# A change to a kernel

A Trainium2 kernel in raw Bass. Each change is traced through the code before it is run; then its result is given, and at the end why.

## The inputs

The reference program's inputs, by name, type and shape:

~~~text
L0_attn_x: float32 [8, 1024, 256]
L0_attn_w_qkva: float32 [768, 256]
L0_attn_gamma: float32 [256]
L0_ffn_router_w: float32 [256, 8]
L0_ffn_w0_kernel: float32 [8, 256, 1368]
L0_ffn_w1_kernel: float32 [8, 256, 1368]
L0_ffn_wo_kernel: float32 [8, 1368, 256]
~~~

## The kernel

This version passes the check below. Parts that the changes do not touch are left out, as marked.

~~~python
from contextlib import ExitStack
import numpy as np
import concourse.bass as bass
from concourse import mybir
F32 = mybir.dt.float32
F32R = mybir.dt.float32r
BF16 = mybir.dt.bfloat16
I32 = mybir.dt.int32
ALU = mybir.AluOpType
ACT = mybir.ActivationFunctionType
AXX = mybir.AxisListType.X
P = 128
PREPARE = 6
LN_EPS = 1e-5
NORM_MIN = 1e-12
FREE_SCATTER = 2
FREE_MUL = 2
# ... lines 18 to 40 stand in the diff
    def begin(self, turn, done=0):
        self.turn, self.n = turn, done
    def link(self, instruction):
        self.n += 1
        instruction.then_inc(self.sem, 1)
        wait(self.eng, self.sem, self.turn, self.per, self.n)
    def end(self):
        assert self.n == self.per, (self.n, self.per)
def lines(ap):
    return ap.rearrange("p (i q c) -> p q i c", q=4, c=4)
def build(nc, x_in, w_qkva, gamma_in, router_in, w0_in, w1_in, wo_in, out):
    G, S, D = x_in.shape
    E, _, H = w0_in.shape
    CAP = (2 * S // E + 3) // 4 * 4
    KD = D // P
    TILES = S // P
    HT = TILES // 2
    T = HT * P
    NCH = 3 * D // P
    HC = -(-H // P)
    HLAST = H - (HC - 1) * P
    ROW = D + 4
    GT1, GT2, EX1, TOK = D, D + 1, D + 2, D + 3
    ESLOTS = G * CAP
    NSLOT = E * ESLOTS
    FT = ESLOTS // T
    FJ = T // P
    BATCH = 2
    NTOK = G * S
    WCOL = 2 * KD * P + D
# ... lines 71 to 81 stand in the diff
        def sem(name):
            return ctx.enter_context(nc.semaphore(name))
        ROWS2 = 2 * FJ * ROW
        xring = sb("xring", [P, 2 * XG + ROWS2])
        assert ROWS2 >= XG
        rows = sb("rows", [P, 2, TILES, ROW])
        xn = sb("xn", [P, HT, D])
        def ahead(name):
            sb(name + "_lead", [P, P - AHEAD - 4])
            tile = sb(name, [P, 2 * KD * T + 8], F32R)[:, 4:4 + 2 * KD * T]
            sb(name + "_tail", [P, AHEAD - 4])
            return tile.rearrange("p (b k t) -> p b k t", b=2, k=KD)
        xThi = ahead("xThi")
        xTlo = ahead("xTlo")
        wThi = sb("wThi", [P, KD, 3 * D], F32R)
        wTlo = sb("wTlo", [P, KD, 3 * D], F32R)
        sig = sb("sig", [P, KD, T])
# ... lines 99 to 105 stand in the diff
        stage = sb("stage", [P, STAGES, WCOL])
        hhi = sb("hhi", [P, 3, T], F32R)
        hlo = sb("hlo", [P, 3, T], F32R)
        ident = sb("ident", [P, P])
        before = sb("before", [P, P], BF16)
        ones = sb("ones", [P, P], BF16)
        router = sb("router", [P, KD, E])
        gamma = sb("gamma", [P, KD])
        halves = sb("halves", [P, 2, 2, HT])
        rank = sb("rank", [P, E])
# ... lines 116 to 133 left out
        dl = sb("dl", [P, TILES, E])
        ex = sb("ex", [P, TILES, E])
        sm = sb("sm", [P, TILES])
        rs = sb("rs", [P, TILES])
        raw = sb("raw", [P, TILES, E])
        eq = sb("eq", [P, TILES, E])
        gate = sb("gate", [P, 2, TILES])
        top = sb("top", [P, 2, TILES])
        mask = sb("mask", [P, 2, TILES, E], BF16)
        cnt1 = sb("cnt1", [P, E])
        pos = sb("pos", [P, 2, TILES, E])
# ... lines 145 to 147 left out
        sloti = sb("sloti", [P, 2, 2, TILES], I32)
        gsel = sb("gsel", [P, 2, FJ])
        gslot = sb("gslot", [P, 2, FJ])
        wraw = rows[:, 0].rearrange("p j c -> p (j c)")[:, 0:NCH * D].rearrange("p (c d) -> p c d", c=NCH)
        rows2 = xring[:, 2 * XG:2 * XG + ROWS2].rearrange("p (b j c) -> p b j c", b=2, j=FJ)
        ysb = xring[:, 0:2 * FJ * D].rearrange("p (b j c) -> p b j c", b=2, j=FJ)
        gel = sig
        hf = y[:, 0]
        bank = [ctx.enter_context(nc.psum_tensor(f"bank{i}", [P, 512], F32)) for i in range(8)]
# ... lines 157 to 159 left out
        lg = bank[7][:, 0:TILES * E]
        cum = bank[7][:, 128:128 + 2 * TILES * E]
        tot = bank[7][:, 384:384 + E]
        up = [bank[2:4], bank[5:7]]
        yb = [bank[4], bank[7]]
        x_loaded = [sem(f"x_loaded{h}") for h in range(2)]
        consts_loaded = sem("consts_loaded")
        wq_loaded = sem("wq_loaded")
        consts_made = sem("consts_made")
# ... lines 169 to 175 stand in the diff
        consts_raw = sem("consts_raw")
        stats_chain1 = sem("stats_chain1")
        fac_chain1 = sem("fac_chain1")
        stats_chain2 = sem("stats_chain2")
        choose_chain = sem("choose_chain")
        place_chain = sem("place_chain")
        gate_chain = sem("gate_chain")
        stats1 = sem("stats1")
# ... lines 184 to 196 left out
        x1_done = sem("x1_done")
# ... lines 198 to 200 left out
        norm2 = sem("norm2")
        x1_stored = [sem(f"x1_stored{h}") for h in range(2)]
# ... lines 203 to 212 left out
        w_staged = [sem(f"w_staged{i}") for i in range(STAGES)]
        w_hi0 = sem("w_hi0")
        w_split0 = sem("w_split0")
        w_hi = sem("w_hi")
        w_split = sem("w_split")
        rows_loaded = [sem(f"rows_loaded{i}") for i in range(2)]
        ft = sem("ft")
        fx_hi = sem("fx_hi")
        fx_lo = sem("fx_lo")
        gate_done = sem("gate_done")
        up0 = sem("up0")
        up1 = sem("up1")
        gelu_done = sem("gelu_done")
        mul_done = sem("mul_done")
        h_hi = sem("h_hi")
        h_lo = sem("h_lo")
        down = sem("down")
# ... lines 230 to 240 stand in the diff
        def pipeline(eng, stage_fn):
# ... lines 242 to 309 stand in the diff
            sync.dma_start(gamma[:, :], gamma_in.rearrange("(k p) -> p k", p=P),
                           allow_slow_non_contiguous=True).then_inc(consts_loaded, 16)
            sync.dma_start(router[:, :, :], router_in.rearrange("(k p) e -> p k e", p=P)).then_inc(consts_loaded, 16)
            sync.dma_start(wraw, w_qkva.rearrange("(c p) d -> p c d", p=P)).then_inc(wq_loaded, 16)
# ... lines 314 to 323 stand in the diff
            empty_slots(Turn(0), batches)
            first_weights(STAGES, STAGES + 2)
            empty_slots(Turn(1), batches[0:2])
            first_weights(STAGES + 2, 2 * STAGES)
# ... lines 328 to 336 stand in the diff
            first_weights(2 * STAGES, HC)
            for m in range(1, FT - 1):
                step(Turn(m * 2))
                slots_are_empty(Turn(m))
                empty_slots(Turn(m + 1), batches[0:2])
                step(Turn(m * 2 + 1))
                empty_slots(Turn(m + 1), batches[2:4])
            slots_are_empty(Turn(FT - 1))
# ... lines 345 to 378 stand in the diff
                pool.sem_inc(scatter_done[h], FREE_SCATTER)
            pool.sem_inc(rows_free, FREE_ROWS)
            pool.memset(ident[:, :], 0.0).then_inc(consts_raw, 1)
            pool.memset(before[:, :], 1.0).then_inc(consts_raw, 1)
            pool.wait_ge(consts_raw, 2)
            pool.affine_select(out=ident[:, :], in_=ident[:, :], compare_op=ALU.not_equal, fill=1.0, base=0,
                               pattern=[[-1, P]], channel_multiplier=1)
            pool.affine_select(out=before[:, :], in_=before[:, :], compare_op=ALU.is_gt, fill=0.0, base=0,
                               pattern=[[1, P]], channel_multiplier=-1)
# ... lines 388 to 395 stand in the diff
            pool.iota(dump[:, :], pattern=[[P, 2 * TILES]], base=NSLOT, channel_multiplier=1,
                      allow_small_or_imprecise_dtypes=True)
            pool.iota(tokid[:, :], pattern=[[P, TILES]], base=0, channel_multiplier=1,
                      allow_small_or_imprecise_dtypes=True)
            pool.memset(slotbase[:, :], float(E * ESLOTS))
            pool.memset(expert_no[:, :], 0.0).then_inc(consts_made, 1)
            def first_weights(hc):
                pool.wait_ge(w_hi0, hc + 1)
                pool.tensor_tensor(wlo[:, hc, :], stage[:, hc % STAGES, :], whi[:, hc, :].bitcast(F32),
                                   ALU.subtract).then_inc(w_split0, 1)
            def powers1(g):
                wait(pool, stats1, g, 1, 1)
                flat = [a[:, :, :, :].rearrange("p h k j -> p (h k j)") for a in (pw1, ve1, halves)]
                pool.tensor_tensor(flat[0], flat[1], flat[2], ALU.pow).then_inc(pow1, 1)
            def powers2(g, h):
                wait(pool, stats2, g, 2, h + 1)
                pool.tensor_tensor(sc2[:, h, :], ve2[:, h, :], halves[:, 0, 0, :], ALU.pow).then_inc(pow2, 1)
            def scatter(g, a, b):
                if a == 0:
# ... lines 415 to 421 stand in the diff
                                                bass.IndirectOffsetOnAxis(sloti[:, g.parity, k, t:t + 1], 0),
                                                rows[:, g.parity, t, :], None).then_inc(scattered[t // HT], 16)
            def end_scatter(g, h):
                wait(pool, scattered[h], g, 16 * 2 * HT, 16 * 2 * HT)
# ... lines 426 to 433 stand in the diff
                    scatter(i.plus(-2), 0, HT)
                if S:
                    powers1(i.plus(2))
                if before_last:
                    powers2(i, 0)
                if Dg:
                    scatter(i.plus(-2), HT, HT + 1)
                if B and not before_last:
                    powers2(i, 0)
                if Dg:
                    end_scatter(i.plus(-2), 0)
                    scatter(i.plus(-2), HT + 1, TILES)
                if B:
                    powers2(i, 1)
                for hc in first[len(first) // 2:]:
                    first_weights(hc)
# ... lines 450 to 467 stand in the diff
        def _(act):
            act.sem_inc(y_read, FJ)
            act.wait_ge(consts_loaded, 32)
            def sigmoid(g, h, ch):
                wait(act, a_done, g, 4, 2 * h + ch + 1)
                act.activation(sig[:, ch, :], pa[:, :], ACT.Sigmoid).then_inc(sig_done, 1)
            def normalise1(g, h):
                wait(act, fac1, g, 1, 1)
# ... lines 476 to 480 left out
            def split1(g, h):
                wait(act, t1, g, 2, h + 1)
                for k in range(KD):
                    act.activation(xThi[:, h, k, :], tA[k][:, :], ACT.Copy, scale=gamma[:, k:k + 1]).then_inc(split_hi, 1)
            def normalise2(g, h):
# ... lines 486 to 488 left out
                for j in range(HT):
                    last = act.activation(rows[:, g.parity, h * HT + j, 0:D], xslot(g, h, j), ACT.Identity,
                                          bias=nb2[:, h, j:j + 1], scale=sc2[:, h, j:j + 1])
                last.then_inc(norm2, 1)
            def read_t2(g, h):
                wait(act, t2, g, 2, h + 1)
                wait(act, logits, g, 2, h)
                for k in range(KD):
                    act.activation(x2nT[:, k, :], tC[k][:, :], ACT.Copy).then_inc(x2nT_done, 1)
            def exponent(g):
                wait(act, shifted, g, 1, 1)
                act.activation(ex[:, :, :], dl[:, :, :], ACT.Exp).then_inc(exps, 1)
            def projection_weights():
                act.wait_ge(wq_t, 1)
                for k in range(KD):
                    for a, b in ((0, 512), (512, NCH * P)):
# ... lines 505 to 521 stand in the diff
                    sigmoid(i, 0, 0)
                if B:
                    sigmoid(i, 0, 1)
                if C:
# ... lines 526 to 532 stand in the diff
                if C:
                    read_t2(i.plus(-1), 0)
                if B:
                    sigmoid(i, 1, 0)
                if A:
                    split1(i.plus(1), 0)
                if C:
                    normalise2(i.plus(-1), 1)
# ... lines 541 to 543 left out
                    normalise1(i.plus(1), 1)
                if C:
                    read_t2(i.plus(-1), 1)
                for hc in first[len(first) // 2:]:
                    first_weights(hc)
                if A:
                    split1(i.plus(1), 1)
            pipeline(act, step)
# ... lines 552 to 559 stand in the diff
                    fetch = t == FT - 1 and not last
# ... lines 561 to 584 stand in the diff
        @block.vector
        def _(dve):
            dve.sem_inc(w_split, HC)
            dve.sem_inc(mul_done, FREE_MUL)
            dve.wait_ge(consts_loaded, 32)
            dve.wait_ge(consts_made, 1)
            in_stats1 = Chain(dve, stats_chain1, 4)
            in_fac1 = Chain(dve, fac_chain1, 4)
            in_stats2 = Chain(dve, stats_chain2, 4)
            in_choose = Chain(dve, choose_chain, 14)
            in_place = Chain(dve, place_chain, 9)
# ... lines 596 to 607 stand in the diff
                if h == 1:
                    dve.tensor_scalar(ve1[:, :, 0, :], mv1[:, :, :, 1], LN_EPS, None, ALU.add)
                    dve.tensor_scalar(ve1[:, :, 1, :], mv1[:, :, :, 1], float(D), None, ALU.mult).then_inc(stats1, 1)
            def factors1(g):
                wait(dve, pow1, g, 1, 1)
                in_fac1.begin(g)
                in_fac1.link(dve.tensor_tensor(nrm[:, :, :], pw1[:, :, 0, :], pw1[:, :, 1, :], ALU.mult))
                in_fac1.link(dve.tensor_scalar(rec[:, :, :], nrm[:, :, :], NORM_MIN, None, ALU.max))
                in_fac1.link(dve.reciprocal(rec[:, :, :], rec[:, :, :]))
                in_fac1.link(dve.scalar_tensor_tensor(out=sc1[:, :, :], in0=pw1[:, :, 0, :], scalar=float(D) ** 0.5,
# ... lines 618 to 621 left out
            def split1(g, h):
                for k in range(KD):
# ... lines 624 to 627 left out
            def recurrence(g, h, ch):
# ... lines 629 to 631 left out
                dve.tensor_tensor_scan(y[:, h, ch, :], sig[:, ch, :], pkv[:, :],
                                       0.0 if h == 0 else y[:, 0, ch, T - 1:T], ALU.mult, ALU.add).then_inc(scan_done, 1)
                wait(dve, scan_done, g, 4, n)
                wait(dve, q_done, g, 4, n)
                wait(dve, back, g, 2, h - 1)
                dve.tensor_tensor(z[:, h, ch, :], pq[:, :], y[:, h, ch, :], ALU.mult).then_inc(z_done, 1)
            def residual(g, h):
                wait(dve, back, g, 2, h + 1)
                for m in range(HT // 2):
                    at = xslot(g, h, 2 * m, 2)
                    last = dve.tensor_tensor(at, at, tC[m][:, :], ALU.add)
# ... lines 643 to 654 stand in the diff
                dve.tensor_scalar(ve2[:, h, :], mv2[:, h, :, 1], LN_EPS, None, ALU.add).then_inc(stats2, 1)
            def factors2(g, h):
                wait(dve, pow2, g, 2, h + 1)
                dve.scalar_tensor_tensor(out=nb2[:, h, :], in0=mv2[:, h, :, 0], scalar=-1.0, in1=sc2[:, h, :],
                                         op0=ALU.mult, op1=ALU.mult).then_inc(fac2, 1)
            def over_experts(ap):
                return ap.unsqueeze(2).to_broadcast([P, TILES, E])
            lg3 = lg.rearrange("p (t e) -> p t e", e=E)
            cum4 = cum.rearrange("p (k t e) -> p k t e", k=2, e=E)
            ranks = rank[:, :].unsqueeze(1).to_broadcast([P, TILES, E])
            def shift(g):
                wait(dve, logits, g, 2, 2)
                in_choose.begin(g)
# ... lines 668 to 692 left out
            def place(g):
                wait(dve, counted, g, 1, 1)
                in_place.begin(g)
# ... lines 696 to 698 left out
                link(dve.tensor_tensor(pos[:, 1, :, :], cum4[:, 1],
                                       cnt1[:, :].unsqueeze(1).to_broadcast([P, TILES, E]), ALU.add))
# ... lines 701 to 719 left out
                dve.tensor_scalar(row[:, :, EX1], top[:, 0, :], -1.0, float(E), ALU.mult, ALU.add)
                dve.tensor_copy(row[:, :, TOK].bitcast(I32), tokid[:, :]).then_inc(routed, 1)
                wait(dve, routed, g, 1, 1)
                link(dve.tensor_scalar(slotbase[:, :], slotbase[:, :], float(CAP), None, ALU.add))
                link(dve.tensor_scalar(tokid[:, :], tokid[:, :], float(S), None, ALU.add))
                in_place.end()
            def projection_weights():
                for k in range(KD):
                    for m, (a, b) in enumerate(((0, 512), (512, NCH * P))):
                        dve.wait_ge(wq_hi, 2 * k + m + 1)
                        dve.tensor_tensor(wTlo[:, k, a:b], bank[2 + 2 * k + m][:, 0:b - a],
# ... lines 731 to 752 stand in the diff
                    residual(i.plus(-1), 0)
                if B:
                    split1(i, 1)
                    recurrence(i, 0, 0)
                if C:
                    statistics2(i.plus(-1), 0)
                if Dg:
                    softmax(i.plus(-2))
# ... lines 761 to 767 left out
                    residual(i.plus(-1), 1)
                if Dg:
                    choose(i.plus(-2), 0)
                    choose(i.plus(-2), 1)
                if C:
                    statistics2(i.plus(-1), 1)
                if B:
                    recurrence(i, 1, 0)
# ... lines 776 to 782 stand in the diff
                    place(i.plus(-2))
                if S:
                    statistics1(i.plus(2), 0)
                if B:
                    recurrence(i, 1, 1)
                if S:
# ... lines 789 to 795 stand in the diff
                for t in range(FT):
                    fetch = t == FT - 1 and not last
# ... lines 798 to 816 stand in the diff
                        for hc in range(HC - 3, HC):
                            next_weights(e, hc)
            experts(dve, expert)
        @block.tensor
        def _(pe):
            pe.sem_inc(down, FREE_DOWN)
            pe.wait_ge(consts_made, 1)
            pe.wait_ge(consts_loaded, 32)
            PARTS = ((0, 0), (0, 1), (1, 0))
            def projection(g, h, ch):
# ... lines 827 to 829 left out
                for dst, which, free, done in ((pa, 2, sig_done, a_done), (pkv, 1, scan_done, kv_done),
                                               (pq, 0, z_done, q_done)):
                    wait(pe, free, g, 4, n)
                    cols = slice((which * KD + ch) * P, (which * KD + ch + 1) * P)
                    for m, (wp, xp) in enumerate(PARTS):
                        for k in range(KD):
                            last = pe.matmul(lines(dst[:, :]), (wThi, wTlo)[wp][:, k, cols],
                                             lines((xThi, xTlo)[xp][:, h, k, :]),
                                             start=m == 0 and k == 0, stop=m == 2 and k == KD - 1)
                    last.then_inc(done, 1)
            def transpose1(g, h):
                wait(pe, norm1, g, 2, h + 1)
                wait(pe, split_lo, g, 4, 2 * h)
                for j in range(HT):
                    for k in range(KD):
                        last = pe.transpose(tA[k][:, j * P:(j + 1) * P], xn[:, j, k * P:(k + 1) * P], ident[:, :])
                last.then_inc(t1, 1)
            def transpose_back(g, h):
# ... lines 848 to 850 left out
                else:
                    wait(pe, x1_done, g, 2, 1)
                for j in range(HT):
                    for k in range(KD):
                        at = (j % 2) * D + k * P
                        last = pe.transpose(tC[j // 2][:, at:at + P], z[:, h, k, j * P:(j + 1) * P], ident[:, :])
                last.then_inc(back, 1)
            def transpose2(g, h):
                wait(pe, norm2, g, 2, h + 1)
                if h == 0:
                    wait(pe, x1_done, g, 2, 2)
                else:
                    wait(pe, x2nT_done, g, 4, 2)
                for j in range(HT):
                    for k in range(KD):
                        last = pe.transpose(tC[k][:, j * P:(j + 1) * P], rows[:, g.parity, h * HT + j, k * P:(k + 1) * P], ident[:, :])
                last.then_inc(t2, 1)
            def route(g, h):
                wait(pe, x2nT_done, g, 4, 2 * h + 2)
                wait(pe, shifted if h == 0 else routed, g, 1, 0)
                for j in range(HT):
                    for k in range(KD):
                        at = (h * HT + j) * E
                        last = pe.matmul(lg[:, at:at + E], x2nT[:, k, j * P:(j + 1) * P], router[:, k, :],
                                         start=k == 0, stop=k == KD - 1)
                last.then_inc(logits, 1)
            def count(g):
                wait(pe, masks, g, 1, 1)
                cum4 = cum.rearrange("p (k t e) -> p k t e", k=2, e=E)
                for t in range(TILES):
                    pe.matmul(cum4[:, :, t, :], before[:, :], mask[:, :, t, :], start=True, stop=t == 0)
                    for u in range(t):
                        pe.matmul(cum4[:, :, t, :], ones[:, :], mask[:, :, u, :], start=False, stop=u == t - 1)
                for t in range(TILES):
                    last = pe.matmul(tot, ones[:, :], mask[:, 0, t, :], start=t == 0, stop=t == TILES - 1)
                last.then_inc(counted, 1)
            pe.wait_ge(wq_loaded, 16)
            for k in range(KD):
                for c in range(NCH):
                    last = pe.transpose(bank[2 + 2 * k + c // 4][:, (c % 4) * P:(c % 4 + 1) * P],
                                        wraw[:, c, k * P:(k + 1) * P], ident[:, :])
# ... lines 892 to 905 stand in the diff
                if B:
                    projection(i, 0, 0)
                if C:
                    transpose_back(i.plus(-1), 1)
                if B:
                    projection(i, 0, 1)
                if B:
                    projection(i, 1, 0)
# ... lines 914 to 916 left out
                    transpose1(i.plus(1), 0)
                if C:
                    route(i.plus(-1), 0)
                if Dg:
                    count(i.plus(-2))
                if B:
                    projection(i, 1, 1)
                if C:
# ... lines 925 to 932 stand in the diff
            pe.wait_ge(w_split0, HC)
            pe.wait_ge(z_done, 4 * G)
            pe.wait_ge(x2nT_done, 4 * G)
# ... lines 936 to 946 stand in the diff
                            at = (w * KD + k) * P
                            last = pe.matmul(lines(up[hc % 2][w][:, :]), (whi, wlo)[wp][:, hc, at:at + P],
                                             lines((xThi, xTlo)[xp][:, t % 2, k, :]),
                                             start=m == 0 and k == 0, stop=m == 2 and k == KD - 1)
# ... lines 951 to 959 stand in the diff
                        last = pe.matmul(lines(yb[j // 2][:, (j % 2) * D:(j % 2 + 1) * D]),
                                         (hhi, hlo)[xp][0:n, hc % 3, j * P:(j + 1) * P],
# ... lines 962 to 974 stand in the diff
                        down_chunk(e, t, hc)
            experts(pe, expert)
    return nc
_INS = ["L0_attn_x", "L0_attn_w_qkva", "L0_attn_gamma", "L0_ffn_router_w", "L0_ffn_w0_kernel", "L0_ffn_w1_kernel",
        "L0_ffn_wo_kernel"]
def kernel(**inputs):
    import numpy as _np
    import concourse.bacc as _bacc
# ... lines 983 to 986 left out
    for name in _INS:
        a = _np.ascontiguousarray(inputs[name])
        arrays[f"in_{name}"] = a
        args.append(nc.dram_tensor(f"in_{name}", a.shape, _mybir.dt.from_np(a.dtype), kind="ExternalInput").ap())
    out = nc.dram_tensor("out_0", arrays["in_L0_attn_x"].shape, F32, kind="ExternalOutput").ap()
# ... lines 992 to 994 left out
~~~

## The check

Each version is built for the chip and then run in the instruction-level simulator with its race detector on. The run must end, and the outputs must be finite and agree with the reference within bounds. A version can fail by a data race, a semaphore race, a deadlock, NaN or inf, wrong values, a read of memory that it has not written, or a refusal by the build. The simulator fills memory that was never written with NaN and refuses most reads of bytes that still belong to an earlier tile.

## Change 1, to the kernel above

~~~diff
--- before.py
+++ after.py
@@ -18,23 +18,16 @@
 FREE_DOWN = 3
 FREE_ROWS = 2
 class Turn:
-    def __init__(self, value, least=None):
+    def __init__(self, value):
         self.value = value
-        self.fixed = least is None
-        self.least = value if least is None else least
     def plus(self, n):
-        return Turn(self.value + n, None if self.fixed else self.least + n)
+        return Turn(self.value + n)
     @property
     def parity(self):
-        return self.least % 2
-    def count(self, per, more):
-        return self.value * per + more
+        return self.value % 2
 def wait(eng, sem, turn, per, more):
-    least = turn.least * per + more
-    if turn.fixed and least <= 0:
-        return
-    assert least > 0
-    eng.wait_ge(sem, turn.count(per, more))
+    if turn.value * per + more > 0:
+        eng.wait_ge(sem, turn.value * per + more)
 class Chain:
     def __init__(self, eng, sem, per):
         self.eng, self.sem, self.per = eng, sem, per
@@ -71,11 +64,11 @@
     STAGES = 4
     XSLOTS = 3
     XG = TILES * D
-    LEAD = -(FJ * ROW) % P
+    LEAD = -(2 * FJ * ROW) % P
     AHEAD = 12
     assert (G, KD, TILES, FT, T, FJ) == (8, 2, 8, 4, 512, 4) and E * 16 <= P
     slots = nc.dram_tensor("slots", [NSLOT + 2 * S, ROW], F32, kind="Internal").ap()
-    sums = nc.dram_tensor("sums", [NTOK + T, D], F32, kind="Internal").ap()
+    out_rows = out.rearrange("g s c -> (g s) c")
     with ExitStack() as ctx:
         def sb(name, shape, dt=F32):
             return ctx.enter_context(nc.sbuf_tensor(name, shape, dt))
@@ -99,7 +92,7 @@
         y = sb("y", [P, 2, KD, T])
         z = sb("z", [P, 2, KD, T])
         x2nT = sb("x2nT", [P, KD, T])
-        fill = sb("fill", [P, FJ, ROW])
+        fill = sb("fill", [P, 2, FJ, ROW])
         sb("lead", [P, LEAD])
         whi = sb("whi", [P, HC, WCOL], F32R)
         wlo = sb("wlo", [P, HC, WCOL], F32R)
@@ -169,7 +162,6 @@
         fill_made = sem("fill_made")
         emptied = sem("emptied")
         prefilled = [sem(f"prefilled{i}") for i in range(2)]
-        sums_tail = sem("sums_tail")
         wq_t = sem("wq_t")
         wq_hi = sem("wq_hi")
         wq_lo = sem("wq_lo")
@@ -230,11 +222,8 @@
         y_read = sem("y_read")
         added = sem("added")
         rows_free = sem("rows_free")
-        apart = {eng: sem(f"apart{i}") for i, eng in enumerate((nc.sync, nc.vector, nc.gpsimd))}
-        out_stored = sem("out_stored")
+        rows_done = sem("rows_done")
         block = ctx.enter_context(nc.Block())
-        def stand_apart(eng):
-            eng.sem_inc(apart[eng], 1)
         def xslot(g, h, j, n=1):
             at = (g.value % XSLOTS) * XG + (h * HT + j) * D
             return xring[:, bass.ds(at, n * D)]
@@ -242,68 +231,62 @@
             for i in range(-2, G + 2):
                 stage_fn(Turn(i))
         def live(i, ahead):
-            return True if not i.fixed else 0 <= i.value + ahead < G
+            return 0 <= i.value + ahead < G
         def experts(eng, fn):
             for e in range(E):
-                fn(Turn(e), e == E - 1)
+                fn(e, e == E - 1)
         def weight_loads(sync, e, hc):
             n = P if hc < HC - 1 else HLAST
             c = slice(hc * P, hc * P + n)
             s = hc % STAGES
-            ev = e.value
             for k, w in enumerate((w0_in, w1_in)):
-                src = w[bass.ds(ev, 1), :, c].rearrange("o (k p) h -> p (o k) h", p=P)
+                src = w[bass.ds(e, 1), :, c].rearrange("o (k p) h -> p (o k) h", p=P)
                 dst = stage[:, s, k * KD * P:(k + 1) * KD * P].rearrange("p (k h) -> p k h", k=KD)[:, :, 0:n]
                 sync.dma_start(dst, src).then_inc(w_staged[s], 16)
             sync.dma_start(stage[0:n, s, 2 * KD * P:WCOL],
-                           wo_in[bass.ds(ev, 1), c, :].rearrange("o h m -> h (o m)")).then_inc(w_staged[s], 16)
+                           wo_in[bass.ds(e, 1), c, :].rearrange("o h m -> h (o m)")).then_inc(w_staged[s], 16)
         per_stage = [len(range(s, HC, STAGES)) for s in range(STAGES)]
         first_chunks = {-1: range(0, 2), 0: range(2, 6), 1: range(6, HC)}
         def staged(eng, e, hc):
             s = hc % STAGES
-            wait(eng, w_staged[s], e, 48 * per_stage[s], 48 * (hc // STAGES + 1))
+            eng.wait_ge(w_staged[s], 48 * per_stage[s] * e + 48 * (hc // STAGES + 1))
         def chunk_before(hc):
             return hc - STAGES if hc >= STAGES else max(c for c in range(HC) if c % STAGES == hc) - HC
         @block.sync
         def _(sync):
-            def wait_apart(signal, turn, per, more):
-                wait(sync, signal, turn, per, more)
-                if not turn.fixed:
-                    stand_apart(sync)
             def ring_half(g, h):
                 at = (g.value % XSLOTS) * XG + h * HT * D
                 return xring[:, bass.ds(at, HT * D)].rearrange("p (j c) -> p j c", j=HT)
             def load_x(g, h):
-                if not g.fixed or g.value >= XSLOTS:
-                    wait_apart(x1_stored[h], g, 16, -16 * (XSLOTS - 1))
-                    wait_apart(norm2, g, 2, -2 * XSLOTS + h + 1)
-                wait_apart(x_loaded[h], g, 16, 0)
+                if g.value >= XSLOTS:
+                    wait(sync, x1_stored[h], g, 16, -16 * (XSLOTS - 1))
+                    wait(sync, norm2, g, 2, -2 * XSLOTS + h + 1)
+                wait(sync, x_loaded[h], g, 16, 0)
                 sync.dma_start(
                     ring_half(g, h),
                     x_in[bass.ds(g.value, 1), h * T:(h + 1) * T, :].rearrange("o (j p) c -> p (o j) c", p=P),
                 ).then_inc(x_loaded[h], 16)
             def store_x1(g, h):
-                wait_apart(x1_done, g, 2, h + 1)
-                wait_apart(x1_stored[h], g, 16, 0)
+                wait(sync, x1_done, g, 2, h + 1)
+                wait(sync, x1_stored[h], g, 16, 0)
                 sync.dma_start(
-                    sums[0:NTOK, :].rearrange("(g t) c -> g t c", g=G)[bass.ds(g.value, 1), h * T:(h + 1) * T, :]
-                    .rearrange("o (j p) c -> p (o j) c", p=P),
+                    out[bass.ds(g.value, 1), h * T:(h + 1) * T, :].rearrange("o (j p) c -> p (o j) c", p=P),
                     ring_half(g, h),
                 ).then_inc(x1_stored[h], 16)
             def first_weights(a, b):
                 for hc in range(a, b):
                     sync.wait_ge(w_split0, chunk_before(hc) + 1)
-                    weight_loads(sync, Turn(0), hc)
+                    weight_loads(sync, 0, hc)
             def empty_slots(t, batches):
                 tile_slots = slots[0:NSLOT, :].rearrange("(e t p j) c -> e t p j c", e=E, t=FT, j=FJ)
                 for q in batches:
-                    wait_apart(prefilled[q % 2], t, 16 * E // 2, 16 * BATCH * (q // 2))
+                    wait(sync, prefilled[q % 2], t, 16 * E // 2, 16 * BATCH * (q // 2))
                     for e in range(q * BATCH, (q + 1) * BATCH):
                         sync.dma_start(tile_slots[e, bass.ds(t.value, 1)].rearrange("o p j c -> p (o j) c"),
-                                       fill[:, :, :]).then_inc(prefilled[q % 2], 16)
+                                       fill[:, t.value // 2, :, :]).then_inc(prefilled[q % 2], 16)
             def slots_are_empty(t):
                 for filled in prefilled:
-                    wait_apart(filled, t, 16 * E // 2, 16 * E // 2)
+                    wait(sync, filled, t, 16 * E // 2, 16 * E // 2)
                 sync.sem_inc(emptied, 2)
             load_x(Turn(0), 0)
             load_x(Turn(0), 1)
@@ -314,10 +297,8 @@
             load_x(Turn(1), 0)
             load_x(Turn(1), 1)
             for hc in range(STAGES):
-                weight_loads(sync, Turn(0), hc)
+                weight_loads(sync, 0, hc)
             sync.wait_ge(fill_made, 1)
-            sync.dma_start(sums[NTOK:NTOK + T, :].rearrange("(p j) c -> p j c", p=P),
-                           fill[:, :, 0:D]).then_inc(sums_tail, 16)
             load_x(Turn(2), 0)
             load_x(Turn(2), 1)
             batches = range(E // BATCH)
@@ -328,9 +309,9 @@
             empty_slots(Turn(1), batches[2:4])
             def step(i):
                 for h in range(2):
-                    if not i.fixed or i.value < G + 1:
+                    if i.value < G + 1:
                         store_x1(i.plus(-1), h)
-                    if not i.fixed or i.value + 2 < G:
+                    if i.value + 2 < G:
                         load_x(i.plus(2), h)
             slots_are_empty(Turn(0))
             step(Turn(1))
@@ -345,34 +326,28 @@
             for i in range(G - 2, G + 1):
                 step(Turn(i))
             def load_rows(e, t):
-                wait_apart(rows_free, e, FT, t + 1)
+                sync.wait_ge(rows_free, FT * e + t + 1)
                 for h in range(2):
                     sync.wait_ge(scatter_done[h], 2 * (t + 1) + FREE_SCATTER)
-                src = slots[0:NSLOT, :].rearrange("(e s) c -> e s c", e=E)[bass.ds(e.value, 1), t * T:(t + 1) * T, :]
+                src = slots[0:NSLOT, :].rearrange("(e s) c -> e s c", e=E)[bass.ds(e, 1), t * T:(t + 1) * T, :]
                 sync.dma_start(rows2[:, t % 2], src.rearrange("o (p j) c -> p (o j) c", p=P)).then_inc(
                     rows_loaded[t % 2], 16)
             last_there = G - 1 - (G - 1 - 2) % XSLOTS
             for h in range(2):
                 sync.wait_ge(x1_stored[h], 16 * (last_there + 1))
             sync.wait_ge(norm2, 2 * (last_there + 1))
-            load_rows(Turn(0), 0)
+            load_rows(0, 0)
             sync.wait_ge(w_split0, HC)
             def expert(e, last):
                 for t in range(FT):
                     if t < FT - 1:
                         load_rows(e, t + 1)
                     elif not last:
-                        load_rows(e.plus(1), 0)
+                        load_rows(e + 1, 0)
                         for hc in range(HC):
-                            wait_apart(w_split, e, HC, HC + chunk_before(hc) + 1)
-                            weight_loads(sync, e.plus(1), hc)
-                    if last:
-                        wait_apart(rows_free, e, FT, t + 1 + FREE_ROWS)
-                        a, b = t * NTOK // FT, (t + 1) * NTOK // FT
-                        sync.dma_start(out.rearrange("g s c -> (g s) c")[a:b, :].rearrange("(p j) c -> p (j c)", p=P),
-                                       sums[a:b, :].rearrange("(p j) c -> p (j c)", p=P)).then_inc(out_stored, 16)
+                            sync.wait_ge(w_split, HC * e + HC + chunk_before(hc) + 1)
+                            weight_loads(sync, e + 1, hc)
             experts(sync, expert)
-            sync.wait_ge(out_stored, 16 * FT)
         @block.gpsimd
         def _(pool):
             for h in range(2):
@@ -388,8 +363,9 @@
             pool.memset(halves[:, :, 0, :], -0.5)
             pool.memset(halves[:, :, 1, :], 0.5)
             pool.memset(ones[:, :], 1.0)
-            pool.memset(fill[:, :, 0:TOK], 0.0)
-            pool.iota(fill[:, :, TOK].bitcast(I32), pattern=[[1, FJ]], base=NTOK,
+            pool.memset(fill[:, :, :, 0:TOK], 0.0)
+            pool.iota(fill[:, 0, :, TOK].bitcast(I32), pattern=[[1, FJ]], base=NTOK - T, channel_multiplier=FJ)
+            pool.iota(fill[:, 1, :, TOK].bitcast(I32), pattern=[[1, FJ]], base=0,
                       channel_multiplier=FJ).then_inc(fill_made, 1)
             pool.iota(rank[:, :], pattern=[[-1, E]], base=E, channel_multiplier=0,
                       allow_small_or_imprecise_dtypes=True)
@@ -415,7 +391,6 @@
                     wait(pool, emptied, g, 1, 2 - g.parity)
                     wait(pool, norm2, g, 2, 2)
                     wait(pool, routed, g, 1, 1)
-                    stand_apart(pool)
                 for t in range(a, b):
                     for k in range(2):
                         pool.indirect_dma_start(slots[:, :],
@@ -426,8 +401,8 @@
                 pool.sem_inc(scatter_done[h], 1)
             def step(i):
                 S, B, Dg = (live(i, n) for n in (2, 0, -2))
-                first = first_chunks.get(i.value, ()) if i.fixed else ()
-                before_last = i.fixed and i.value == G - 1
+                first = first_chunks.get(i.value, ())
+                before_last = i.value == G - 1
                 for hc in first[0:len(first) // 2]:
                     first_weights(hc)
                 if Dg:
@@ -450,18 +425,16 @@
                 if Dg:
                     end_scatter(i.plus(-2), 1)
             pipeline(pool, step)
-            pool.wait_ge(sums_tail, 16)
             for h in range(2):
                 pool.wait_ge(x1_stored[h], 16 * G)
             def expert(e, last):
                 for t in range(FT):
-                    wait(pool, y_read, e, FT * FJ, FJ * (t + 1) + FJ)
-                    stand_apart(pool)
                     for j in range(FJ):
+                        pool.wait_ge(y_read, FT * FJ * e + FJ * t + j + 1 + FJ)
                         idx = rows2[:, t % 2, j, TOK:TOK + 1].bitcast(I32)
-                        pool.indirect_dma_start(sums[:, :], bass.IndirectOffsetOnAxis(idx, 0),
+                        pool.indirect_dma_start(out_rows, bass.IndirectOffsetOnAxis(idx, 0),
                                                 ysb[:, t % 2, j, :], None, compute_op=ALU.add).then_inc(added, 16)
-                    wait(pool, added, e, 16 * FJ * FT, 16 * FJ * (t + 1))
+                    pool.wait_ge(added, 16 * FJ * FT * e + 16 * FJ * (t + 1))
                     pool.sem_inc(rows_free, 1)
             experts(pool, expert)
         @block.scalar
@@ -505,17 +478,17 @@
                         act.activation(wThi[:, k, a:b], bank[2 + 2 * k + a // 512][:, 0:b - a],
                                        ACT.Copy).then_inc(wq_hi, 1)
             def first_weights(hc):
-                staged(act, Turn(0), hc)
+                staged(act, 0, hc)
                 act.activation(whi[:, hc, :], stage[:, hc % STAGES, :], ACT.Copy).then_inc(w_hi0, 1)
             def prepare(e, t):
                 for k in range(KD):
-                    wait(act, ft, e, KD * FT, KD * t + k + 1)
+                    act.wait_ge(ft, KD * FT * e + KD * t + k + 1)
                     act.activation(xThi[:, t % 2, k, :], tA[k][:, :], ACT.Copy).then_inc(fx_hi, 1)
             def step(i):
                 A, B, C, Dg = live(i, 1), live(i, 0), live(i, -1), live(i, -2)
-                if i.fixed and i.value == G + 1:
-                    prepare(Turn(0), 0)
-                first = first_chunks.get(i.value, ()) if i.fixed else ()
+                if i.value == G + 1:
+                    prepare(0, 0)
+                first = first_chunks.get(i.value, ())
                 if Dg:
                     exponent(i.plus(-2))
                 if B:
@@ -526,7 +499,7 @@
                     normalise2(i.plus(-1), 0)
                 if A:
                     normalise1(i.plus(1), 0)
-                if i.fixed and i.value == -1:
+                if i.value == -1:
                     projection_weights()
                 for hc in first[0:len(first) // 2]:
                     first_weights(hc)
@@ -552,8 +525,8 @@
             for h in range(2):
                 act.wait_ge(x1_stored[h], 16 * G)
             def next_weights(e, hc):
-                staged(act, e.plus(1), hc)
-                wait(act, down, e, HC * FT, HC * (FT - 1) + hc + 1 + FREE_DOWN)
+                staged(act, e + 1, hc)
+                act.wait_ge(down, HC * FT * e + HC * (FT - 1) + hc + 1 + FREE_DOWN)
                 act.activation(whi[:, hc, :], stage[:, hc % STAGES, :], ACT.Copy).then_inc(w_hi, 1)
             def expert(e, last):
                 for t in range(FT):
@@ -561,24 +534,27 @@
                     for hc in range(HC):
                         n = P if hc < HC - 1 else HLAST
                         c = HC * t + hc
-                        wait(act, up0, e, HC * FT, c + 1)
+                        act.wait_ge(up0, HC * FT * e + c + 1)
                         act.activation(gel[0:n, hc % 2, :], up[hc % 2][0][0:n, :],
                                        ACT.Gelu_apprx_tanh).then_inc(gelu_done, 1)
-                        wait(act, mul_done, e, HC * FT, c + 1 + FREE_MUL)
+                        act.wait_ge(mul_done, HC * FT * e + c + 1 + FREE_MUL)
                         user = c - 3 if hc >= 3 else c - hc - HC + max(q for q in range(HC) if q % 3 == hc)
-                        wait(act, down, e, HC * FT, user + 1 + FREE_DOWN)
+                        act.wait_ge(down, HC * FT * e + user + 1 + FREE_DOWN)
                         act.activation(hhi[0:n, hc % 3, :], hf[0:n, hc % 2, :], ACT.Copy).then_inc(h_hi, 1)
                         if hc == PREPARE and (t < FT - 1 or not last):
-                            prepare(*(e, t + 1) if t < FT - 1 else (e.plus(1), 0))
+                            prepare(*(e, t + 1) if t < FT - 1 else (e + 1, 0))
                         if fetch and hc >= 3:
                             next_weights(e, hc - 3)
                     if fetch:
                         for hc in range(HC - 3, HC):
                             next_weights(e, hc)
-                    wait(act, down, e, HC * FT, HC * (t + 1) + FREE_DOWN)
-                    wait(act, gate_done, e, FT, t + 1)
-                    wait(act, rows_free, e, FT, t + 1)
+                    act.wait_ge(gate_done, FT * e + t + 1)
+                    act.wait_ge(rows_free, FT * e + t + 1)
                     for j in range(FJ):
+                        if j == 0:
+                            act.wait_ge(rows_done, FT * e + t + 1)
+                        elif j == FJ // 2:
+                            act.wait_ge(down, HC * FT * e + HC * (t + 1) + FREE_DOWN)
                         act.activation(ysb[:, t % 2, j, :], yb[j // 2][:, (j % 2) * D:(j % 2 + 1) * D], ACT.Copy,
                                        scale=gslot[:, t % 2, j:j + 1]).then_inc(y_read, 1)
             experts(act, expert)
@@ -596,12 +572,10 @@
             in_gate = Chain(dve, gate_chain, FT + 1)
             def statistics1(g, h):
                 wait(dve, x_loaded[h], g, 16, 16)
-                stand_apart(dve)
                 in_stats1.begin(g, 2 * h)
                 for j in range(HT):
                     last = dve.bn_stats(st1[:, h, j, :], xslot(g, h, j))
                 in_stats1.link(last)
-                stand_apart(dve)
                 for j in range(HT):
                     last = dve.bn_aggr(mv1[:, h, j, :], st1[:, h, j, :])
                 in_stats1.link(last)
@@ -643,12 +617,10 @@
                 last.then_inc(x1_done, 1)
             def statistics2(g, h):
                 wait(dve, x1_done, g, 2, h + 1)
-                stand_apart(dve)
                 in_stats2.begin(g, 2 * h)
                 for j in range(HT):
                     last = dve.bn_stats(st2[:, h, j, :], xslot(g, h, j))
                 in_stats2.link(last)
-                stand_apart(dve)
                 for j in range(HT):
                     last = dve.bn_aggr(mv2[:, h, j, :], st2[:, h, j, :])
                 in_stats2.link(last)
@@ -731,22 +703,22 @@
                                           wThi[:, k, a:b].bitcast(F32), ALU.subtract).then_inc(wq_lo, 1)
             def prepare(e, t):
                 p = t % 2
-                wait(dve, rows_loaded[p], e, 16 * FT // 2, 16 * (t // 2 + 1))
+                dve.wait_ge(rows_loaded[p], 16 * FT // 2 * e + 16 * (t // 2 + 1))
                 dve.scalar_tensor_tensor(out=gsel[:, 0, :], in0=rows2[:, p, :, EX1], scalar=expert_no[:, :],
                                          in1=rows2[:, p, :, GT1], op0=ALU.is_equal, op1=ALU.mult)
-                in_gate.begin(e, t)
+                in_gate.begin(Turn(e), t)
                 in_gate.link(dve.scalar_tensor_tensor(out=gsel[:, 1, :], in0=rows2[:, p, :, EX1],
                                                       scalar=expert_no[:, :], in1=rows2[:, p, :, GT2],
                                                       op0=ALU.not_equal, op1=ALU.mult))
                 dve.tensor_tensor(gslot[:, p, :], gsel[:, 0, :], gsel[:, 1, :], ALU.add).then_inc(gate_done, 1)
                 for k in range(KD):
-                    wait(dve, fx_hi, e, KD * FT, KD * t + k + 1)
+                    dve.wait_ge(fx_hi, KD * FT * e + KD * t + k + 1)
                     dve.tensor_tensor(xTlo[:, p, k, :], tA[k][:, :], xThi[:, p, k, :].bitcast(F32),
                                       ALU.subtract).then_inc(fx_lo, 1)
             def step(i):
                 S, A, B, C, Dg = (live(i, n) for n in (2, 1, 0, -1, -2))
-                if i.fixed and i.value == G + 1:
-                    prepare(Turn(0), 0)
+                if i.value == G + 1:
+                    prepare(0, 0)
                 if Dg:
                     shift(i.plus(-2))
                 if C:
@@ -776,7 +748,7 @@
                 if C:
                     factors2(i.plus(-1), 1)
                 if A:
-                    if i.fixed and i.value == -1:
+                    if i.value == -1:
                         projection_weights()
                     split1(i.plus(1), 0)
                 if Dg:
@@ -789,7 +761,7 @@
                     statistics1(i.plus(2), 1)
             pipeline(dve, step)
             def next_weights(e, hc):
-                wait(dve, w_hi, e, HC, hc + 1)
+                dve.wait_ge(w_hi, HC * e + hc + 1)
                 dve.tensor_tensor(wlo[:, hc, :], stage[:, hc % STAGES, :], whi[:, hc, :].bitcast(F32),
                                   ALU.subtract).then_inc(w_split, 1)
             def expert(e, last):
@@ -798,19 +770,19 @@
                     for hc in range(HC):
                         n = P if hc < HC - 1 else HLAST
                         c = HC * t + hc
-                        wait(dve, gelu_done, e, HC * FT, c + 1)
-                        wait(dve, up1, e, HC * FT, c + 1)
+                        dve.wait_ge(gelu_done, HC * FT * e + c + 1)
+                        dve.wait_ge(up1, HC * FT * e + c + 1)
                         dve.tensor_tensor(hf[0:n, hc % 2, :], up[hc % 2][1][0:n, :], gel[0:n, hc % 2, :],
                                           ALU.mult).then_inc(mul_done, 1)
-                        wait(dve, h_hi, e, HC * FT, c + 1)
+                        dve.wait_ge(h_hi, HC * FT * e + c + 1)
                         dve.tensor_tensor(hlo[0:n, hc % 3, :], hf[0:n, hc % 2, :], hhi[0:n, hc % 3, :].bitcast(F32),
                                           ALU.subtract).then_inc(h_lo, 1)
                         if hc == PREPARE and t < FT - 1:
                             prepare(e, t + 1)
                         elif hc == PREPARE and not last:
-                            in_gate.begin(e, FT)
+                            in_gate.begin(Turn(e), FT)
                             in_gate.link(dve.tensor_scalar(expert_no[:, :], expert_no[:, :], 1.0, None, ALU.add))
-                            prepare(e.plus(1), 0)
+                            prepare(e + 1, 0)
                         if fetch and hc >= 3:
                             next_weights(e, hc - 3)
                     if fetch:
@@ -892,14 +864,14 @@
             last.then_inc(wq_t, 1)
             def prepare(e, t):
                 p = t % 2
-                wait(pe, rows_loaded[p], e, 16 * FT // 2, 16 * (t // 2 + 1))
+                pe.wait_ge(rows_loaded[p], 16 * FT // 2 * e + 16 * (t // 2 + 1))
                 for k in range(KD):
                     for j in range(FJ):
                         last = pe.transpose(tA[k][:, j * P:(j + 1) * P], rows2[:, p, j, k * P:(k + 1) * P], ident[:, :])
                     last.then_inc(ft, 1)
             def step(i):
                 A, B, C, Dg = live(i, 1), live(i, 0), live(i, -1), live(i, -2)
-                if i.fixed and i.value == 0:
+                if i.value == 0:
                     pe.wait_ge(wq_lo, 2 * KD)
                 if C:
                     transpose_back(i.plus(-1), 0)
@@ -925,8 +897,8 @@
                     transpose2(i.plus(-1), 1)
                 if A:
                     transpose1(i.plus(1), 1)
-                if i.fixed and i.value == G:
-                    prepare(Turn(0), 0)
+                if i.value == G:
+                    prepare(0, 0)
                 if C:
                     route(i.plus(-1), 1)
             pipeline(pe, step)
@@ -936,11 +908,11 @@
             def up_chunk(e, t, hc):
                 c = HC * t + hc
                 if t == 0:
-                    wait(pe, w_split, e, HC, hc + 1)
+                    pe.wait_ge(w_split, HC * e + hc + 1)
                 if hc == 0:
-                    wait(pe, fx_lo, e, KD * FT, KD * (t + 1))
+                    pe.wait_ge(fx_lo, KD * FT * e + KD * (t + 1))
                 user = c - 2 if hc >= 2 else c - hc - HC + max(q for q in range(HC) if q % 2 == hc)
-                wait(pe, mul_done, e, HC * FT, user + 1 + FREE_MUL)
+                pe.wait_ge(mul_done, HC * FT * e + user + 1 + FREE_MUL)
                 for w, done in ((0, up0), (1, up1)):
                     for m, (wp, xp) in enumerate(PARTS):
                         for k in range(KD):
@@ -951,9 +923,9 @@
                     last.then_inc(done, 1)
             def down_chunk(e, t, hc):
                 n = P if hc < HC - 1 else HLAST
-                wait(pe, h_lo, e, HC * FT, HC * t + hc + 1)
+                pe.wait_ge(h_lo, HC * FT * e + HC * t + hc + 1)
                 if hc == 0:
-                    wait(pe, y_read, e, FT * FJ, FJ * t + FJ)
+                    pe.wait_ge(y_read, FT * FJ * e + FJ * t + FJ)
                     pe.wait_ge(routed, G)
                 for j in range(FJ):
                     for m, (wp, xp) in enumerate(PARTS):
@@ -962,13 +934,15 @@
                                          lines((whi, wlo)[wp][0:n, hc, 2 * KD * P:WCOL]),
                                          start=hc == 0 and m == 0 and j % 2 == 0,
                                          stop=hc == HC - 1 and m == 2, skip_group_check=True)
+                    if hc == HC - 1 and j == FJ // 2 - 1:
+                        last.then_inc(rows_done, 1)
                 last.then_inc(down, 1)
             def expert(e, last):
                 for t in range(FT):
                     for hc in range(HC):
                         up_chunk(e, t, hc)
                         if hc == PREPARE and (t < FT - 1 or not last):
-                            prepare(*(e, t + 1) if t < FT - 1 else (e.plus(1), 0))
+                            prepare(*(e, t + 1) if t < FT - 1 else (e + 1, 0))
                         if hc >= 2:
                             down_chunk(e, t, hc - 2)
                     for hc in range(HC - 2, HC):
~~~

### Trace

1. The diff in order.
   - Turn loses `least`, `fixed` and `count`; `wait` skips targets of 0 or less.
   - LEAD follows a doubled `fill`. `sums` goes and `out_rows`, a view of `out`, comes.
   - Semaphores `sums_tail`, `apart` and `out_stored` go; `rows_done` comes.
   - `experts` passes integers; waits become explicit `wait_ge`.
   - Sync: `store_x1` writes `out`; `empty_slots` reads `fill[:, t.value // 2]`; the tail fill and the final copies go.
   - Pool: two iotas into `fill`; `y_read` is awaited per j; the scatter-add goes to `out_rows`.
   - ACT: the final read of `yb` waits `rows_done` at j=0 and `down` at j=2. DVE loses `stand_apart`.
   - PE: the last down chunk increments `rows_done` after j=1.

2. Shapes. The assert gives G=8, KD=2, TILES=8, FT=4, T=512, FJ=4, so D=256, S=1024, NTOK=8192, ROW=260. The view of `slots` as (e t p j) needs ESLOTS = 4*128*4 = 2048, so CAP=256. That makes E=8, with four batches, as `batches[2:4]` expects. Tile t of an expert is slots 512t to 512t+511, which is groups 2t and 2t+1.

3. Could padding slots collide with real tokens in a scatter-add? The Trainium skill's DMA page says that an index repeated in one accumulating DMA loses an addend, and that overlapping accumulates in flight lose writes.
   - `fill[:, 0]` names `NTOK - T + FJ*p + j`, tokens 7680 to 8191, in group 7. `fill[:, 1]` names 0 to 511, in group 0.
   - `t.value // 2` gives 0, 0, 1, 1 for t=0..3. Tile 0 holds tokens 0 to 2047 and tile 1 holds 2048 to 4095, both with padding from 7680 up. Tile 2 holds 4096 to 6143 and tile 3 holds 6144 to 8191, both with padding below 512. The sets are disjoint.
   - Padding is distinct inside a tile, since `FJ*p+j` is one-to-one over 512 slots. A real token occurs at most once per expert, provided the left-out choice lines pick two different experts. The group mapping rests on `slotbase` growing by CAP and `tokid` by S per group.
   - The four DMAs of a tile therefore touch disjoint rows.

4. Can two tiles overlap in flight? After the four DMAs comes `pool.wait_ge(added, 16 * FJ * FT * e + 16 * FJ * (t + 1))`: 64 for e=0,t=0; 640 for e=2,t=1 (2*256+128); 2048 for e=7,t=3. Each is every increment issued so far, so the full count is met before the next tile. Group 7's padding adds in tile 0 land before tile 3's real adds start.

5. What does a padding slot add? `pool.memset(fill[:, :, :, 0:TOK], 0.0)` zeros GT1, GT2, EX1 and the data. Both `gsel` terms are a comparison times zero, so `gslot` is 0. The row's up products are 0 and the down product is 0, so zero is added to an existing finite value.

6. Who writes `out` before the adds? `store_x1(g, h)` covers each group and half, with i from 1 through G giving g=0..7. Pool runs `pool.wait_ge(x1_stored[h], 16 * G)` for both halves before the first expert. Each store waits for the previous total, so 128 can only mean all eight. The largest index is 8191 and `out_rows` has 8192 rows, so it is in bounds. The last write to `out` is covered by pool's last `added` wait, so the missing final copy leaves nothing unawaited.

7. `fill` readiness. The memset and both iotas are on Pool, with only the second iota incrementing `fill_made`. Can a core have the first iota unfinished then? The skill's GPSIMD page says that a core starts the next instruction when its own share is done and that completion needs all eight cores' writes drained. Each core writes its own 16 partitions, so the earlier writes are in. Sync waits `fill_made` before `empty_slots`. The slice [P, FJ, ROW] matches the destination.

8. The split wait on `down`. In the last chunk PE runs j=0,1 into `yb[0]` = bank4, then j=2,3 into bank7. The increment on the m=2 matmul of j=1 fires on completion, and matmuls complete in program order per the skill's TensorE page, so bank4 is final.
   - ACT reads bank4 for j=0,1 while PE writes bank7: different banks. At j=2 it waits `down` to HC*(n+1)+3, with n=FT*e+t, which covers bank7.
   - `rows_done` targets are 1, 2, ..., 32, with one increment per tile.
   - The next tile's first down chunk waits `y_read` for 4n+4, where 4 is the initial credit, so all four reads of the previous tile are done before `start` on bank4. Up chunks write banks 2, 3, 5 and 6.

9. Per-j scatter. Pool waits 4n+j+5. With credit 4, tile 0 j=0 needs 5, which is ACT's first copy; tile 9 j=2 needs 43 = 4+36+3; the last needs 4+128 = 132. ACT is in order, so the count identifies the copy. The idx word in `rows2` is ordered through `rows_loaded`, DVE's `gate_done`, then ACT. `ysb[t % 2]` reuse: ACT waits `rows_free` n+1, credit 2, so tile n-2 is fully added. `load_rows` uses the same count for `rows2`.

10. Is there a circle? ACT at a tile's end now needs `gate_done` (made in the previous tile's PREPARE), `rows_free` (tile n-2), then PE's chunk. PE's last chunk needs `h_lo`, which ACT's earlier `hhi` copy feeds. In a fetch tile `next_weights` still demands the final `down` first, so the early read merely gains nothing there. No cycle forms.

11. Bare waits with possibly nonpositive targets. ACT's `user` is at least -3, so user+1+3 is at least 1; PE's `user` is at least -2, giving at least 1. Sync's `HC + chunk_before(hc) + 1` is at least HC-3. All are positive and equal to the old values. Remaining Turn use is consistent: `in_gate.begin(Turn(e), t)` keeps Chain's arithmetic.

12. Removed `stand_apart` calls. They incremented only `apart`, on which no printed line waits. The bn_stats to bn_aggr dependence keeps the wait inside `link`. No ordering leaves with them.

13. Space. `fill` goes from 1040 to 2080 floats and LEAD from 112 to 96: 4096 bytes more per partition, with 2176 = 17*128 keeping the alignment. Printed tensors without weights come to about 34,000 floats, some 136 KB, plus 6144*HC bytes; several small tensors are left out. HC up to 11 fits in about 208 KiB; 12 would be close.

14. Weighing. The riskiest new access is the padding rows' accumulate into live rows of `out`; the two-way choice of `fill` half against tile groups closes it, with the `added` wait between tiles. The early read of bank4 is closed by `rows_done`. The residual doubt is the 4 KiB growth against `HC`. The forecast is that the version passes.

Verdict before the run: it passes the check (chance of passing: 86 in 100).

### Result

The version passed the check. It also gave the right result on a Trainium2 chip.

## Why change 1 passed

A near version failed with a data race:

~~~text
PsumBankConflict: PSUM bank conflict (core 0): Activation READ(bank4) and the earlier PE WRITE(bank4) both use PSUM bank 4, partitions 0-31, and nothing orders them: the earlier instruction is PE instruction #1726 and engine Activation is only synchronized with PE instructions through #1723.
Prior Instruction I-10221 :  PE Matmult out=[dt.float32@bank4_set+256:[[512, 128], [4, 4], [16, 16], [1, 4]]] in=[dt.float32r@wlo_set+8192:[[8448, 88], [4, 4], [16, 16], [1, 4]], dt.float32r@hhi_set+640:[[1536, 88], [1, 128]]] start_tensor_calc=False stop_tensor_calc=True tile_size=(128, 128) tile_position=(0, 0)  update:S[rows_done]++1
[cut]
~~~

From that version to this one:

~~~diff
--- before.py
+++ after.py
@@ -552,7 +552,7 @@
                     act.wait_ge(rows_free, FT * e + t + 1)
                     for j in range(FJ):
-                        if j < FJ - 1:
-                            act.wait_ge(rows_done, FT * (FJ - 1) * e + (FJ - 1) * t + j + 1)
-                        else:
+                        if j == 0:
+                            act.wait_ge(rows_done, FT * e + t + 1)
+                        elif j == FJ // 2:
                             act.wait_ge(down, HC * FT * e + HC * (t + 1) + FREE_DOWN)
                         act.activation(ysb[:, t % 2, j, :], yb[j // 2][:, (j % 2) * D:(j % 2 + 1) * D], ACT.Copy,
@@ -935,5 +935,5 @@
                                          start=hc == 0 and m == 0 and j % 2 == 0,
                                          stop=hc == HC - 1 and m == 2, skip_group_check=True)
-                    if hc == HC - 1 and j < FJ - 1:
+                    if hc == HC - 1 and j == FJ // 2 - 1:
                         last.then_inc(rows_done, 1)
                 last.then_inc(down, 1)
~~~

The easiest place to break is ACT's final copy out of `yb`, which, outside the tiles that fetch the next weights, can now start before the last down chunk is finished. `yb = [bank[4], bank[7]]` and `yb[j // 2]` put j=0,1 in bank 4 and j=2,3 in bank 7. The guard must therefore follow banks, not single j values.

Here `rows_done` is incremented under `j == FJ // 2 - 1`, on the third matmul of j=1, PE's last write to bank 4 in that tile. ACT waits for it at j=0. At `j == FJ // 2` it waits for the whole chunk through `down` before reading bank 7.

The near version incremented after j=0, 1 and 2, and ACT waited before each copy. At j=0 it was released while PE still wrote j=1 into the other half of bank 4. The message fits: output `bank4_set+256` and stationary `hhi_set+640` (hidden chunk slot 1, j=1) are j=1's columns, with ACT synchronized only through #1723. With three matmuls per j, #1723 is j=0's last and #1726 is j=1's last.

The message requires order on the bank although the columns differ. The Trainium skill's PSUM page says the same of the chip: two engines in one bank and quadrant at once collide, disjoint columns included. The near version on a chip: not run.

The trace in hindsight. The forecast was right. Step 8 decided it: it separated bank 4 from bank 7 and placed the increment on j=1's last matmul.

Step 3 leaned on left-out lines for two distinct experts per token, while the growth of `slotbase` by `CAP` and of `tokid` by `S` is printed in `place`; the correct outputs leave no sign of a fault there. Step 13 left `HC` open. The message now gives it: `wlo` has a row of 8448 elements, and `WCOL` is 2*2*128+256 = 768, so HC = 11. The build accepted the space.

To carry over. When a read of PSUM is moved ahead of the end of a matmul group, check that what it waits on covers the last matmul into that bank in the partition quadrants read, not just the last into the columns read.
